# A change to a kernel

A Trainium2 kernel in raw Bass. Each change is traced through the code before it is run; then its result is given, and at the end why.

## The inputs

From the reference program:

~~~python
kernel_name = 'mk_cond_seq_d4_seqx_r4_98c09a'
~~~

The reference program's inputs, by name, type and shape:

~~~text
x: float32 [2, 1024, 256]
cond_1024: float32 [2, 256]
L0_cond_attention_weights: float32 [256, 16]
L0_cond_temperature: float32 [1, 1, 16]
L0_cond_values: float32 [256, 16, 64]
L0_cond_operator: float32 [1024, 256]
L0_cond_ff1: float32 [512, 256]
L0_cond_ff1_bias: float32 [1, 1, 256]
L0_cond_ff2: float32 [256, 256]
L0_cond_ff2_bias: float32 [1, 1, 256]
L0_cond_ln_gamma: float32 [256]
L0_cond_ln_beta: float32 [256]
L1_cond_norm1_w: float32 [256]
L1_cond_film1_w: float32 [256, 512]
L1_cond_film1_b: float32 [512]
L1_cond_q_w: float32 [256, 256]
L1_cond_q_b: float32 [256]
L1_cond_k_w: float32 [256, 256]
L1_cond_k_b: float32 [256]
L1_cond_v_w: float32 [256, 256]
L1_cond_v_b: float32 [256]
L1_cond_proj_w: float32 [256, 256]
L1_cond_proj_b: float32 [256]
L1_cond_norm2_w: float32 [256]
L1_cond_film2_w: float32 [256, 512]
L1_cond_film2_b: float32 [512]
L1_cond_mlp_w1: float32 [256, 1024]
L1_cond_mlp_b1: float32 [1024]
L1_cond_mlp_w2: float32 [1024, 256]
L1_cond_mlp_b2: float32 [256]
L2_cond_ln_g: float32 [256]
L2_cond_ln_b: float32 [256]
L2_cond_Wg: float32 [256, 256]
L2_cond_bg: float32 [256]
L2_cond_Wb: float32 [256, 256]
L2_cond_bb: float32 [256]
L2_cond_Wqkv: float32 [768, 256]
L2_cond_bqkv: float32 [768]
L2_cond_Wp: float32 [256, 256]
L2_cond_bp: float32 [256]
L2_cond_W1: float32 [1024, 256]
L2_cond_b1: float32 [1024]
L2_cond_W2: float32 [256, 1024]
L2_cond_b2: float32 [256]
L3_cond_W_ada: float32 [256, 256]
L3_cond_b_ada: float32 [256]
L3_cond_ln1_g: float32 [256]
L3_cond_ln1_b: float32 [256]
L3_cond_Wqkv: float32 [3072, 256]
L3_cond_qn_g: float32 [64]
L3_cond_qn_b: float32 [64]
L3_cond_kn_g: float32 [64]
L3_cond_kn_b: float32 [64]
L3_cond_Wout: float32 [256, 1024]
L3_cond_mlp_g: float32 [256]
L3_cond_mlp_b: float32 [256]
L3_cond_Wgate: float32 [8, 256]
L3_cond_fc1s: float32 [8, 1024, 256]
L3_cond_b1s: float32 [8, 1024]
L3_cond_fc2s: float32 [8, 256, 1024]
L3_cond_b2s: float32 [8, 256]
~~~

## The kernel

This version passes the check below. Parts that the changes do not touch are left out, as marked.

~~~python
from contextlib import ExitStack
import concourse.bass as bass
from concourse import mybir
F32 = mybir.dt.float32
BF16 = mybir.dt.bfloat16
F32R = mybir.dt.float32r
U32 = mybir.dt.uint32
ALU = mybir.AluOpType
ACT = mybir.ActivationFunctionType
AX = mybir.AxisListType
P = 128
B, S, D = 2, 1024, 256
T = B * S // P
TB = S // P
KF = D // P
C = 512
NC = B * S // C
TC = C // P
H = 16
PASSES = ((0, 0), (0, 1), (1, 0))
# ... lines 21 to 26 left out
    def sem(self, name):
        self.held.append(self.nc.alloc_semaphore(name=name))
        return self.held[-1]
# ... lines 30 to 43 left out
    def sb(self, name, shape, dt=F32):
        return self.ctx.enter_context(self.nc.sbuf_tensor(f"{self.name}_{name}", shape, dt))
    def ps(self, name, shape=(P, C), dt=F32):
        return self.ctx.enter_context(self.nc.psum_tensor(f"{self.name}_{name}", list(shape), dt))
    def sem(self, name):
        return self.sems.sem(f"{self.name}_{name}")
# ... lines 50 to 59 left out
        self.loaded, self.summed, self.read, self.made = (s.sem(f"film_{n}") for n in ("loaded", "summed", "read", "made"))
    def sp_load(self, sp):
        w = self.w
        for kf in range(KF):
# ... lines 64 to 87 left out
                dve.tensor_scalar(g["gain"][:, i, k, :], raw[:, i, k, :], 1.0, nw[i][:, k:k + 1],
                                  ALU.add, ALU.mult).then_inc(self.made, 1)
                dve.tensor_copy(g["shift"][:, i, k, :], raw[:, i, KF + k, :]).then_inc(self.made, 1)
# ... lines 91 to 103 left out
        self.sc = s.sb("later_silu", [P, KF, B])
        self.loaded, self.kept, self.spread, self.silus, self.cols, self.rows, self.step_, self.read = (
            s.sem(f"later_{n}") for n in ("loaded", "kept", "spread", "silu", "col_sums", "row_sums", "step", "read"))
# ... lines 107 to 132 left out
        for i, (wt, v) in enumerate(((self.wgT, condT), (self.wbT, condT), (self.waT, self.sc))):
# ... lines 134 to 170 left out
            self.step(dve, dve.tensor_scalar(g["gain2"][:, k, :], gm[:, k, :], self.lg[:, k:k + 1], None, ALU.mult))
            self.step(dve, dve.scalar_tensor_tensor(g["shift2"][:, k, :], gm[:, k, :], self.lb[:, k:k + 1], bt[:, k, :],
                                                    ALU.mult, ALU.add))
# ... lines 174 to 189 left out
class CentredWeights:
    HD = 64
    NQ = 3 * H * 64
# ... lines 193 to 197 left out
        self.loaded, self.kept, self.totals, self.means, self.centred, self.rounded, self.rest = (
            s.sem(f"centre_{n}") for n in ("loaded", "kept", "totals", "means", "centred", "rounded", "rest"))
# ... lines 200 to 211 left out
    def pool_centre(self, pool, k):
# ... lines 213 to 226 left out
        for i in range(3):
            at = slice(i * 2 * C, (i + 1) * 2 * C)
            hi, lo = (self.g[n][:, k * self.NQ + i * 2 * C:k * self.NQ + (i + 1) * 2 * C] for n in ("w3hi", "w3lo"))
# ... lines 230 to 232 left out
def layer0(nc, sems, g, x, w, w1, w2, w3, nt):
    EPS_ATT, EPS_LN = 1e-30, 1e-6
    FT = H * 64 // P
    with Stage(nc, sems, "l0") as s:
        X, xT = g["X"], g["xT"]
        aw = s.sb("aw", [P, KF, H])
        val = [s.sb(f"val_{n}", [P, KF, H * 64], F32R) for n in ("hi", "lo")]
        op = [s.sb(f"op_{n}", [P, FT, D], F32R) for n in ("hi", "lo")]
        ff1 = s.sb("ff1", [P, 2 * KF, D])
        ff1o = [s.sb(f"ff1o_{n}", [P, KF, D], F32R) for n in ("hi", "lo")]
# ... lines 243 to 248 left out
        cp = [s.sb(f"csum_{n}", [P, KF, C], F32R) for n in ("hi", "lo")]
# ... lines 250 to 257 left out
        ap = [s.sb(f"aT_{n}", [P, 3, C], F32R) for n in ("hi", "lo")]
        oT = s.sb("oT", [P, KF, C])
        oTp = [s.sb(f"oT_{n}", [P, KF, C], F32R) for n in ("hi", "lo")]
# ... lines 261 to 267 left out
        bank = [s.ps(f"bank{i}") for i in range(8)]
# ... lines 269 to 281 left out
        ident = g["ident"]
# ... lines 283 to 308 left out
        NW = 16 * (2 + KF + 1 + 3)
# ... lines 310 to 375 left out
        def _(act):
# ... lines 377 to 390 left out
            for b in range(B):
                act.wait_ge(attmax, b + 1)
                for c in range(S // C):
                    act.activation(att[:, b * S + c * C:b * S + (c + 1) * C], scores[b * 2 + c][0:H, :], ACT.Exp,
                                   bias=nbias[:, b:b + 1], scale=temp[:, 0:1]).then_inc(attexp, 1)
# ... lines 396 to 409 left out
            for c in range(NC):
# ... lines 411 to 433 left out
                for m in range(KF):
                    act.wait_ge(f1s, c * KF + m + 1)
                    act.activation(r1[:, m, :], bank[6 + m][:, :], ACT.Relu, bias=b1[:, m:m + 1]).then_inc(f1c, 1)
# ... lines 437 to 439 left out
        def _(pe):
# ... lines 441 to 499 left out
            for c in range(NC):
# ... lines 501 to 520 left out
                if c == 0:
                    pe.wait_ge(wload, NW)
# ... lines 523 to 546 left out
        def _(dve):
# ... lines 548 to 556 left out
            def csum_lo(c):
                dve.wait_ge(chi, (c + 1) * KF)
                for k in range(KF):
                    dve.tensor_tensor(cp[1][:, k, :], csum[:, k, c * C:(c + 1) * C], cp[0][:, k, :].bitcast(F32),
                                      ALU.subtract).then_inc(clo, 1)
# ... lines 562 to 580 left out
            PIECES = 4
            def rows(c, i):
                w_ = C // PIECES
# ... lines 584 to 602 left out
            dve.tensor_tensor(rhl[32:32 + H, 0, :], att[:, 0:C], rhl[0:H, 0, :].bitcast(F32), ALU.subtract).then_inc(los, 1)
            maxima(1)
            for h in range(2):
                dve.wait_ge(whi, KF + h + 1)
                at = slice(h * FT // 2, (h + 1) * FT // 2)
                dve.tensor_tensor(op[1][:, at, :], op32[:, at, :], op[0][:, at, :].bitcast(F32), ALU.subtract).then_inc(olo, 1)
            dve.wait_ge(whi, KF + 3)
            dve.tensor_tensor(ff1o[1][:, :, :], ff1[:, KF:2 * KF, :], ff1o[0][:, :, :].bitcast(F32), ALU.subtract).then_inc(olo, 1)
# ... lines 611 to 619 left out
            def layernorm(c):
                dve.wait_ge(rstds, c + 1)
                for tt in range(c * TC, (c + 1) * TC):
                    dve.tensor_scalar(X[:, tt, :], res[:, tt, :], mv[:, tt, 0:1], rstd[:, tt:tt + 1],
                                      ALU.subtract, ALU.mult).then_inc(lnd, 1)
            for c in range(NC):
# ... lines 626 to 655 left out
                for m in range(KF):
                    dve.tensor_tensor(oTp[1][:, m, :], oT[:, m, :], oTp[0][:, m, :].bitcast(F32), ALU.subtract).then_inc(ohi, 1)
# ... lines 658 to 667 left out
class NormTurn:
    def __init__(self, s, X, gain, shift, ident, banks, eps, mean=True, bufs=2, name="norm"):
        self.X, self.gain, self.shift, self.ident, self.banks = X, gain, shift, ident, banks
# ... lines 671 to 684 left out
    def dve_stats(self, dve, c):
# ... lines 686 to 688 left out
        for i, t in enumerate(range(c * TC, (c + 1) * TC)):
# ... lines 690 to 704 left out
    def dve_norm(self, dve, c):
# ... lines 706 to 708 left out
        for t in range(TC):
            tt = c * TC + t
            slot = self.slot(c, t)
            if self.mean:
                ins = dve.tensor_scalar(slot, self.X[:, tt, :], self.mv[:, tt, 0:1], self.rstd[:, tt:tt + 1],
                                        ALU.subtract, ALU.mult)
# ... lines 715 to 717 left out
    def pe_turn(self, pe, c):
# ... lines 719 to 721 left out
        for kf in range(KF):
            for t in range(TC):
                mm = pe.transpose(self.banks[kf][:, t * P:(t + 1) * P],
                                  self.slot(c, t)[:, kf * P:(kf + 1) * P], self.ident[:, :])
            mm.then_inc(self.turned, 1)
    def act_scale(self, act, c):
        b = c * C // S
        for kf in range(KF):
            act.wait_ge(self.turned, c * KF + kf + 1)
            act.activation(self.out[:, c % self.bufs, kf, :], self.banks[kf][:, :], ACT.Identity,
                           bias=self.shift[:, kf, b:b + 1], scale=self.gain[:, kf, b:b + 1]).then_inc(self.ready, 1)
    def wait_ready(self, eng, c):
        eng.wait_ge(self.ready, (c + 1) * KF)
class CarriedNorm(NormTurn):
# ... lines 736 to 745 left out
    def attach(self, s, gain, shift, ident, banks, parts=None):
        self.gain, self.shift, self.ident, self.banks = gain, shift, ident, banks
        self.xnB = s.sb("norm_xn", [P, TC, D])
        self.out = s.sb("norm_out", [P, self.bufs, KF, C])
        self.parts = parts
        if parts:
            self.written, self.split = s.sem("norm_written"), s.sem("norm_split")
        return self
    def act_scale_parts(self, act, c):
        b = c * C // S
        if c >= self.bufs:
            act.wait_ge(self.split, (c - self.bufs + 1) * KF)
        for kf in range(KF):
            act.wait_ge(self.turned, c * KF + kf + 1)
            for to, sem in ((self.out[:, c % self.bufs, kf, :], self.written), (self.parts[0][:, c % self.bufs, kf, :], self.ready)):
                act.activation(to, self.banks[kf][:, :], ACT.Identity, bias=self.shift[:, kf, b:b + 1],
                               scale=self.gain[:, kf, b:b + 1]).then_inc(sem, 1)
    def split_low(self, eng, c):
        for kf in range(KF):
            eng.wait_ge(self.ready, c * KF + kf + 1)
            eng.tensor_tensor(self.parts[1][:, c % self.bufs, kf, :], self.out[:, c % self.bufs, kf, :],
                              self.parts[0][:, c % self.bufs, kf, :].bitcast(F32), ALU.subtract).then_inc(self.split, 1)
# ... lines 768 to 772 left out
def columns(ap):
    return ap.rearrange("(k p) -> p k", p=P)
def layer1_qkv(nc, sems, g, w, norm):
    with Stage(nc, sems, "l1qkv") as s:
        full, vf = s.sb("qk", [P, 2 * KF, C]), s.sb("v", [P, TC, D])
        X = g["X"]
        wq, wk, wv = (g[f"l1_{n}"] for n in ("qw", "kw", "vw"))
        st, mv, rstd = s.sb("l0_st", [P, TC, 6]), s.sb("l0_mv", [P, TC, 2]), s.sb("l0_rstd", [P, TC])
        bq, bk = s.sb("bq", [P, KF]), s.sb("bk", [P, KF])
# ... lines 782 to 791 stand in the diff
        SC = float(D) ** -0.5
        @block.sync
        def _(sp):
            sp.dma_start(bq[:, :], columns(w["qb"]), allow_slow_non_contiguous=True).then_inc(loaded, 16)
            sp.dma_start(bk[:, :], columns(w["kb"]), allow_slow_non_contiguous=True).then_inc(loaded, 16)
# ... lines 797 to 803 stand in the diff
            act.wait_ge(loaded, 48)
            act.activation(bqs[:, :], bq[:, :], ACT.Copy, scale=SC).then_inc(scaled, 1)
            act.wait_ge(scaled, 1)
            def qk(c):
                for n, (bias, sc) in enumerate(((bqs, SC), (bk, 1.0))):
                    for m in range(KF):
# ... lines 810 to 822 stand in the diff
        @block.tensor
# ... lines 824 to 847 stand in the diff
        def _(dve):
            last = T - TC
            nt.dve_norm(dve, 1)
            for i in range(TC):
                dve.bn_stats(st[:, i, :], X[:, last + i, :]).then_inc(chain0, 1)
            for i in range(TC):
                dve.wait_ge(chain0, i + 1)
                dve.bn_aggr(mv[:, i, :], st[:, i, :]).then_inc(chain0, 1)
            dve.wait_ge(chain0, 2 * TC)
            dve.tensor_scalar(rstd[:, :], mv[:, :, 1], 1e-6, None, ALU.add).then_inc(chain0, 1)
            dve.wait_ge(chain0, 2 * TC + 1)
            dve.reciprocal(rstd[:, :], rstd[:, :]).then_inc(inverse0, 1)
            nt.dve_stats(dve, 2)
            for i in range(TC):
                dve.scalar_tensor_tensor(X[:, last + i, :], X[:, last + i, :], mv[:, i, 0:1], g["l0_gam"],
                                         ALU.subtract, ALU.mult).then_inc(gained0, 1)
            dve.wait_ge(root0, 1)
            for i in range(TC):
                dve.wait_ge(gained0, i + 1)
                dve.scalar_tensor_tensor(X[:, last + i, :], X[:, last + i, :], rstd[:, i:i + 1], g["l0_bet"],
# ... lines 868 to 876 stand in the diff
                        dve.wait_ge(vl, (c - 1) * TC + t + 1)
                    dve.tensor_tensor(vf[:, t, :], bank[6 + t // 2][:, (t % 2) * D:(t % 2 + 1) * D],
                                      bv[:, :], ALU.add).then_inc(vc, 1)
                for t in range(TC):
                    dve.wait_ge(vc, c * TC + t + 1)
                    dve.tensor_copy(g["vp"][0][:, c * TC + t, :], vf[:, t, :]).then_inc(vh, 1)
            for c in range(NC):
                if c + 2 < NC:
                    nt.dve_norm(dve, c + 2)
                values(c)
                if c == 0:
                    dve.wait_ge(done0, TC)
# ... lines 889 to 897 stand in the diff
                    tt = c * TC + t
                    pool.wait_ge(vh, tt + 1)
                    pool.tensor_tensor(g["vp"][1][:, tt, :], vf[:, t, :], g["vp"][0][:, tt, :].bitcast(F32),
                                       ALU.subtract).then_inc(vl, 1)
def layer1_attention(nc, sems, g, w, nt):
    with Stage(nc, sems, "l1att") as s:
        X, qp, kp, vp, ident = g["X"], g["qp"], g["kp"], g["vp"], g["ident"]
        wp, bp = s.sb("wp", [P, KF, D]), g["l1_bp"]
        prob = s.sb("prob", [P, 2, S])
        pT = [s.sb(f"pT_{n}", [P, 2, TB, C], F32R) for n in ("hi", "lo")]
# ... lines 908 to 912 left out
        (loaded, xbs, scores, maxes, exps, filled, his, emptied, outs, outc, inverse) = (s.sem(n) for n in (
            "loaded", "bias_added", "scores", "maxes", "exps", "ring_filled", "turned_hi", "ring_emptied", "out_sum",
            "out_copied", "inverse"))
# ... lines 916 to 931 left out
        def _(pe):
            use = [0]
            def turn(t):
                pe.wait_ge(exps, t + 1)
                for half in range(2):
                    if use[0] >= 2:
                        pe.wait_ge(emptied, use[0] - 1)
                    for i in range(TC):
                        mm = pe.transpose(ring[use[0] % 2][:, i * P:(i + 1) * P],
                                          prob[:, t % 2, (half * TC + i) * P:(half * TC + i + 1) * P], ident[:, :])
                    mm.then_inc(filled, 1)
                    use[0] += 1
            def mix(gr):
# ... lines 945 to 948 left out
                for m in range(KF):
                    for k in range(TB):
                        for i, (x, y) in enumerate(PASSES):
# ... lines 952 to 967 left out
            for t in range(T + 1):
                if t < T:
# ... lines 970 to 972 left out
                    for c in range(S // C):
                        for kf in range(KF):
                            for i, (x, y) in enumerate(PASSES):
# ... lines 976 to 985 left out
        def _(dve):
            use, added = [0], {}
            def empty(t):
                for half in range(2):
                    dve.wait_ge(his, 2 * t + half + 1)
                    dve.tensor_tensor(place(1, t, half), ring[use[0] % 2][:, :].rearrange("p (k q) -> p k q", k=TC),
                                      place(0, t, half).bitcast(F32), ALU.subtract).then_inc(emptied, 1)
# ... lines 993 to 1023 left out
        def _(act):
            def high(t):
                for half in range(2):
# ... lines 1027 to 1030 left out
                    act.activation(place(0, t, half), ring[use % 2][:, :].rearrange("p (k q) -> p k q", k=TC),
                                   ACT.Copy).then_inc(his, 1)
            for t in range(T + 1):
                if t >= 1:
                    high(t - 1)
                if t < T:
# ... lines 1037 to 1039 left out
                    act.activation(prob[:, t % 2, :], score[t % 2][:, :], ACT.Exp, bias=nmax[:, t:t + 1],
# ... lines 1041 to 1044 left out
                if t >= 1 and t % TC == 0:
# ... lines 1046 to 1048 left out
                    for m in range(KF):
                        act.wait_ge(outs, gr * KF + m + 1)
                        act.activation(oT[:, m, :], ob[m][:, :], ACT.Copy).then_inc(outc, 1)
def layer1_mlp(nc, sems, g, w, w2nd, norm, nxt):
    F = 4 * D // P
    with Stage(nc, sems, "l1mlp") as s:
        X = g["X"]
# ... lines 1056 to 1059 left out
        yp = [s.sb(f"y_{n}", [P, 2, F, C], F32R) for n in ("hi", "lo")]
        w1p = [s.sb(f"w1_{n}", [P, KF, 4 * D], F32R) for n in ("hi", "lo")]
        w2p = [s.sb(f"w2_{n}", [P, F, D], F32R) for n in ("hi", "lo")]
        xp = [s.sb(f"x_{n}", [P, 2, KF, C], F32R) for n in ("hi", "lo")]
        bank = [s.ps(f"bank{i}") for i in range(8)]
        nt = norm.attach(s, g["gain"][:, 1], g["shift"][:, 1], g["ident"], bank[0:2])
        xbs, ups, upc, yhs, yls, downs, downc, whs, wls, xhs, xls = (s.sem(n) for n in (
# ... lines 1067 to 1069 left out
        wloaded, loaded = [s.sem(f"w{i + 1}_loaded") for i in range(2)], s.sem("biases_loaded")
# ... lines 1071 to 1088 left out
        def _(pool):
            pool.wait_ge(loaded, 32)
            for c in range(NC):
                if c >= 2:
                    pool.wait_ge(downs, (c - 1) * 2)
                for j in range(F):
                    n = c * F + j
                    pool.wait_ge(yhs, n + 1)
                    pool.tensor_tensor(yp[1][:, c % 2, j, :], y[:, n % 4, :], yp[0][:, c % 2, j, :].bitcast(F32),
                                       ALU.subtract).then_inc(yls, 1)
# ... lines 1099 to 1101 left out
        def _(act):
            def high(quads):
                for q in quads:
                    src, hi, lo = quarters[q]
                    if q >= 2:
                        act.wait_ge(wloaded[q // 4], 16)
                    act.activation(hi, src, ACT.Copy).then_inc(whs, 1)
# ... lines 1109 to 1113 left out
            for c in range(NC):
# ... lines 1115 to 1117 left out
                for j in range(F):
# ... lines 1119 to 1124 left out
                    act.activation(y[:, n % 4, :], bank[2 + n % 4][:, :], ACT.Gelu, bias=b1[:, j:j + 1]).then_inc(upc, 1)
# ... lines 1126 to 1128 left out
        def _(pe):
            nt.pe_turn(pe, 0)
            def down(c):
                pe.wait_ge(yls, (c + 1) * F)
                pe.wait_ge(wls, 6)
# ... lines 1134 to 1143 left out
            for c in range(NC):
# ... lines 1145 to 1147 left out
                for j in range(F):
                    n = c * F + j
                    if n == 0 or n == F // 2:
                        pe.wait_ge(first_lo if n == 0 else wls, 2)
# ... lines 1152 to 1163 left out
        def _(dve):
            def split(c):
# ... lines 1166 to 1170 left out
                for kf in range(KF):
                    dve.wait_ge(xhs, c * KF + kf + 1)
                    dve.tensor_tensor(xp[1][:, c % 2, kf, :], nt.out[:, c % 2, kf, :], xp[0][:, c % 2, kf, :].bitcast(F32),
                                      ALU.subtract).then_inc(xls, 1)
# ... lines 1175 to 1180 left out
            def low(quads, made):
                for q in quads:
                    src, hi, lo = quarters[q]
                    dve.wait_ge(whs, q + 1)
                    dve.tensor_tensor(lo, src, hi.bitcast(F32), ALU.subtract).then_inc(made, 1)
# ... lines 1186 to 1211 left out
def load_head_part(sp, tiles, parts, n, part, hd, loaded):
    (K, Q), (q, k) = tiles, parts
    p_, c = divmod(part, 2)
    r = slice(c * hd, (c + 1) * hd)
    sp.dma_start(Q[r, p_, :].bitcast(F32), q[p_, n, :, :]).then_inc(loaded, 16)
    sp.dma_start(K[r, p_, :].bitcast(F32), k[p_, n, :, c * C:(c + 1) * C]).then_inc(loaded, 16)
class Heads:
# ... lines 1219 to 1222 left out
        self.V, self.out, self.ident, self.hd, self.vscale = V, out, ident, hd, vscale
        self.pending = pending
        self.K, self.Q = ([t, s.sb(n, shape, F32R)] for t, n, shape in zip(tiles, "KQ", ([P, 2, C], [P, 2, S])))
        self.vs = s.sb("vs", [P, 2, TB, hd])
# ... lines 1227 to 1233 left out
        self.loaded = [s.sem(f"loaded{i}") for i in range(2)]
# ... lines 1235 to 1262 left out
        for sem, value in self.pending:
# ... lines 1264 to 1278 left out
    def pe_program(self, pe):
# ... lines 1280 to 1291 left out
        def turn(g):
            pe.wait_ge(self.scaled, g + 1)
# ... lines 1294 to 1322 left out
    def empty(self, eng, g, half):
# ... lines 1324 to 1332 left out
        else:
            eng.activation(dst, src, ACT.Copy).then_inc(self.emptied_a, 1)
# ... lines 1335 to 1349 left out
    def act_program(self, act):
        def ocopy(n):
            act.wait_ge(self.outs, n + 1)
            self.need(act, self.stored[n % 2], 32 * (n // 2))
            act.activation(self.osb[:, n % 2, :], self.ob[n % 2][:, :], ACT.Copy).then_inc(self.ocopied, 1)
# ... lines 1355 to 1367 left out
    def pool_program(self, pool):
        for g in range(TB * self.N):
            q = g % 4
            pool.wait_ge(self.invs, g + 1)
            pool.tensor_scalar(self.prob[:, q, :], self.prob[:, q, :], self.inv[:, q:q + 1], self.vscale,
                               ALU.mult, ALU.mult).then_inc(self.scaled, 1)
# ... lines 1374 to 1383 left out
class NarrowPairs:
# ... lines 1385 to 1396 left out
        self.vs = s.sb("vs", [P, self.SLOTS, 2, TB, self.mw])
# ... lines 1398 to 1401 left out
        self.shift = s.sb("shift", [P, 4 * TB])
# ... lines 1403 to 1405 left out
        self.loaded = [s.sem(f"loaded{i}") for i in range(self.SLOTS)]
# ... lines 1407 to 1420 left out
    def sp_program(self, sp):
# ... lines 1422 to 1435 left out
        def place_shift(m):
            u = m % self.SLOTS
            sp.wait_ge(self.turned, m + 1)
            for h in range(2):
                for q in range(4):
                    r, row = 32 * q + h * 2 * TB, 64 * h + self.SPLIT
                    sp.dma_start(self.Q[u][row:row + 2, :].bitcast(F32).rearrange("a (t q w) -> a t q w", t=TB, q=4)[:, :, q, :],
                                 self.shift[r:r + 2 * TB, :]).then_inc(self.shifted, 16)
        for sem, value in self.pending:
# ... lines 1445 to 1468 left out
    def pe_program(self, pe):
# ... lines 1470 to 1496 left out
        def mix(m, k, part):
# ... lines 1498 to 1504 left out
            for h in range(2):
                for c in range(2):
                    r = self.mw * (2 * h + c)
                    mm = pe.matmul(self.ob[r:r + self.mw, at:at + w], self.vs[:, m % self.SLOTS, h, k, :],
# ... lines 1509 to 1527 left out
    def dve_program(self, dve):
        for m in self.TURNS:
            for k in range(TB):
# ... lines 1531 to 1533 left out
                if not self.there(mr):
                    continue
# ... lines 1536 to 1540 left out
                if tr == TB - 1:
# ... lines 1542 to 1544 left out
                    parts = self.parts_nm[:, :].rearrange("p (h a t) -> p h a t", h=2, a=2)
                    dve.tensor_copy(parts[:, :, 0, :], nm).then_inc(self.high, 1)
                    dve.wait_ge(self.high, mr + 1)
                    dve.tensor_tensor(parts[:, :, 1, :], nm, parts[:, :, 0, :].bitcast(F32), ALU.subtract).then_inc(self.split, 1)
                    dve.wait_ge(self.split, mr + 1)
                    self.need(dve, self.shifted, 8 * 16 * mr)
                    dve.transpose(self.shift[:, :], self.parts_nm[:, :].bitcast(F32)).then_inc(self.turned, 1)
        for c in range(NC // B):
            self.first.dve_divide(dve, c)
    def act_program(self, act):
        def ocopy(m):
            act.wait_ge(self.mixed, TB * (m + 1))
            self.need(act, self.stored[m % 2], 16 * self.STORES * (m // 2))
            act.activation(self.osb[:, m % 2, :], self.ob[:, :], ACT.Copy).then_inc(self.ocopied, 1)
        for m in self.TURNS:
            for k in range(TB):
                g = TB * m + k
                for h in (1, 0):
                    if h == 0 and k == self.LAG - 1 and self.there(m - 1):
                        ocopy(m - 1)
                    if not self.there(m):
                        continue
# ... lines 1567 to 1573 left out
    def pool_program(self, pool):
        for u in range(self.SLOTS):
            pool.memset(self.vs[:, u, :, :, :], 1.0 / self.vscale).then_inc(self.constants, 1)
        for m in range(self.N):
# ... lines 1578 to 1583 left out
            for h in range(2):
                ins = pool.tensor_copy(self.vs[:, m % self.SLOTS, h, :, 0:self.hd], self.V[:, 2 * m + h, :, :])
            ins.then_inc(self.staged, 1)
def layer2_qkv(nc, sems, g, w, norm):
    HD = D // H
    with Stage(nc, sems, "l2qkv") as s:
        X, V, wT = g["X"], g["V2"], g["w2qkvT"]
        wv_ = wT[:, :].rearrange("p (k m c) -> p k c m", k=KF, c=3)
        bc, br = g["bc2"], g["br2"]
        full = s.sb("full", [P, 2, 4, C])
# ... lines 1594 to 1606 stand in the diff
        @block.sync
        def _(sp):
            for c in range(NC):
                b, at = c * C // S, c * C % S
                if c >= 2:
                    m = c - 2
                    sp.wait_ge(ones, 2 * (m + 1))
                    load_pair(sp, (g["l2K"][m], g["l2Q"][m]), g["q2k2"], m, HD, early)
                for n in range(4):
                    qk, m = divmod(n, KF)
                    for part, (src, made) in enumerate(((hi, his), (lo, los))):
                        sp.wait_ge(made, c * 4 + n + 1)
                        h0 = b * H + m * (P // HD)
                        sp.dma_start(g["q2k2"][qk][h0:h0 + P // HD, part, :, at:at + C],
                                     src[:, c % 2, n, :].bitcast(F32)).then_inc(stored, 16)
                if c + 1 < NC:
                    sp.wait_ge(stored, (c + 1) * 8 * 16)
            sp.wait_ge(early, 2 * 8 * 16)
# ... lines 1625 to 1646 stand in the diff
                    act.wait_ge(sums, c * 4 + n + 1)
                    if n == 0 and c >= 2:
                        act.wait_ge(los, (c - 1) * 4)
                    act.activation(full[:, c % 2, n, :], bank[2 + n][:, :], ACT.Identity,
                                   bias=bc[:, m, i:i + 1]).then_inc(fulls, 1)
            for c in range(NC):
# ... lines 1653 to 1659 stand in the diff
        @block.tensor
# ... lines 1661 to 1697 stand in the diff
        def _(dve):
            nt.dve_norm(dve, 1)
            nt.dve_stats(dve, 3)
            bv = br[:, 2:3 * D:3].rearrange("p (h d) -> p h d", h=H)
            def split(c):
                b = c * C // S
                if c >= 2:
                    dve.wait_ge(stored, (c - 1) * 8 * 16)
                for n in range(4):
                    dve.wait_ge(fulls, c * 4 + n + 1)
                    dve.tensor_copy(hi[:, c % 2, n, :], full[:, c % 2, n, :]).then_inc(his, 1)
                    dve.wait_ge(his, c * 4 + n + 1)
                    dve.tensor_tensor(lo[:, c % 2, n, :], full[:, c % 2, n, :], hi[:, c % 2, n, :].bitcast(F32),
                                      ALU.subtract).then_inc(los, 1)
                for t in range(TC):
                    dve.wait_ge(vs, c * 2 + t // 2 + 1)
                    dve.tensor_tensor(V[:, b * H:(b + 1) * H, (c * TC + t) % TB, :],
                                      bank[6 + t // 2][:, (t % 2) * D:(t % 2 + 1) * D].rearrange("p (h d) -> p h d", h=H),
                                      bv, ALU.add).then_inc(vc, 1)
            for c in range(NC):
                if c + 2 < NC:
                    nt.dve_norm(dve, c + 2)
                split(c)
def heads_stage(nc, sems, g, name, form, parts, V, out, hd, vscale, side, tiles, pending, first=None):
    with Stage(nc, sems, name) as s:
        heads = form(s, parts, V, out, g["ident"], hd, vscale, tiles, pending)
# ... lines 1724 to 1740 left out
class HeadsToTokens:
    J = H * 64 // P
    PIECES, LOADS = J * D // C, 4
    def __init__(self, sems, g, out):
        self.out, self.raw, self.wT = out, g["o3T"], g["w3oT"]
        self.parts = [g["w3o_hi"], g["w3o_lo"]]
        self.loaded = [sems.sem(f"l3o_loaded{c}") for c in range(NC)]
        self.high, self.split = sems.sem("l3o_weights_hi"), sems.sem("l3o_weights_lo")
# ... lines 1749 to 1753 left out
    def pool_split(self, pool, i):
        at = slice(i * C, (i + 1) * C)
        pool.tensor_copy(self.parts[0][:, at], self.wT[:, at]).then_inc(self.high, 1)
        pool.wait_ge(self.high, i + 1)
        pool.tensor_tensor(self.parts[1][:, at], self.wT[:, at], self.parts[0][:, at].bitcast(F32), ALU.subtract).then_inc(self.split, 1)
def project_out(nc, sems, g, name, o):
    J, W = o.J, 32
    with Stage(nc, sems, name) as s:
        X, ident = g["X"], g["ident"]
        parts = [s.sb(f"oT_{n}", [P, 2, J, C], F32R) for n in ("hi", "lo")]
        xT = s.sb("xT", [P, 2, KF, C])
        wg, byexpert = s.sb("wgate", [P, KF, W]), s.sb("by_expert", [P, C])
        bank = [s.ps(f"bank{i}") for i in range(4)]
# ... lines 1767 to 1784 left out
        def _(act):
            def copy(c):
                for kf in range(KF):
# ... lines 1788 to 1790 left out
                    act.activation(xT[:, c % 2, kf, :], tb[kf][:, :], ACT.Copy).then_inc(xcopied, 1)
            for c in range(NC):
# ... lines 1793 to 1795 left out
                for j in range(J):
                    act.activation(parts[0][:, c % 2, j, :], o.raw[:, c % 2, j, :], ACT.Copy).then_inc(his, 1)
# ... lines 1798 to 1801 left out
        def _(pe):
            def turn(c):
# ... lines 1804 to 1806 left out
                for kf in range(KF):
                    for t in range(TC):
                        mm = pe.transpose(tb[kf][:, t * P:(t + 1) * P], X[:, c * TC + t, kf * P:(kf + 1) * P], ident[:, :])
# ... lines 1810 to 1815 left out
            pe.wait_ge(o.split, o.PIECES)
            for c in range(NC):
                for t in range(TC):
# ... lines 1819 to 1821 left out
                    for j in range(J):
                        if t == 0:
                            pe.wait_ge(los, c * J + j + 1)
                        for p_, (x, y) in enumerate(PASSES):
                            mm = pe.matmul(bank[n % 4][:, (t % 2) * D:(t % 2 + 1) * D], parts[x][:, c % 2, j, t * P:(t + 1) * P],
                                           o.parts[y][:, j * D:(j + 1) * D], start=j == 0 and p_ == 0, stop=j == J - 1 and p_ == 2)
# ... lines 1828 to 1838 left out
            for t in range(TC):
                mm = pe.transpose(tb[0][:, t * P:(t + 1) * P], byexpert[:, t * P:(t + 1) * P], ident[:, :])
            mm.then_inc(back, 1)
        @block.vector
        def _(dve):
            def low(c):
                for j in range(J):
# ... lines 1846 to 1848 left out
                    dve.tensor_tensor(parts[1][:, c % 2, j, :], o.raw[:, c % 2, j, :], parts[0][:, c % 2, j, :].bitcast(F32),
                                      ALU.subtract).then_inc(los, 1)
# ... lines 1851 to 1864 left out
class ResultsL2:
    HD, J = D // H, KF
# ... lines 1867 to 1877 left out
        self.loaded, self.inv_loaded = ([sems.sem(f"l2o_{n}{c}") for c in range(NC)] for n in ("loaded", "inverses_loaded"))
# ... lines 1879 to 1886 left out
    def pool_bias(self, pool):
        X = self.g["X"]
# ... lines 1889 to 1919 left out
class NormTurnParts(NormTurn):
    def __init__(self, *args, **kw):
        super().__init__(*args, **kw)
        s, name = args[0], kw.get("name", "norm")
        self.parts = [s.sb(f"{name}_{n}", [P, self.bufs, KF, C], F32R) for n in ("hi", "lo")]
        self.written, self.split = s.sem(f"{name}_written"), s.sem(f"{name}_split")
    def act_scale(self, act, c):
        b = c * C // S
        if c >= self.bufs:
            act.wait_ge(self.split, (c - self.bufs + 1) * KF)
        for kf in range(KF):
            act.wait_ge(self.turned, c * KF + kf + 1)
            for to, sem in ((self.out[:, c % self.bufs, kf, :], self.written), (self.parts[0][:, c % self.bufs, kf, :], self.ready)):
                act.activation(to, self.banks[kf][:, :], ACT.Identity, bias=self.shift[:, kf, b:b + 1],
                               scale=self.gain[:, kf, b:b + 1]).then_inc(sem, 1)
    def dve_split(self, dve, c):
        for kf in range(KF):
            dve.wait_ge(self.written, c * KF + kf + 1)
            dve.wait_ge(self.ready, c * KF + kf + 1)
            dve.tensor_tensor(self.parts[1][:, c % self.bufs, kf, :], self.out[:, c % self.bufs, kf, :],
                              self.parts[0][:, c % self.bufs, kf, :].bitcast(F32), ALU.subtract).then_inc(self.split, 1)
    def wait_split(self, eng, c):
        eng.wait_ge(self.split, (c + 1) * KF)
def layer3_qkv(nc, sems, g, w, o):
    HD, W = 64, H * 64
    OUT, LATER = {1: 2, 5: 3}, {2: 1, 6: 2, 10: 3}
    J, wo, eps = o.J, g["w2pT"], 1e-5
    with Stage(nc, sems, "l3qkv") as s:
        X, wp, ident = g["X"], (g["w3hi"], g["w3lo"]), g["ident"]
        tb = s.ps("turns", (P, W))
        sumb = [s.ps(f"{n}_sum", (P, W)) for n in ("q", "k", "v")]
        nt = NormTurnParts(s, X, g["gain3"], g["shift3"], ident, [tb[:, kf * C:(kf + 1) * C] for kf in range(KF)], 1e-5)
        qk = s.sb("qk", [P, 2, 2 * W])
        hi, lo = s.sb("hi", [P, 2, W], F32R), s.sb("lo", [P, 2, W], F32R)
# ... lines 1954 to 1959 left out
        full = s.sb("full", [P, 2, W])
        early = s.sem("first_head")
        (sums, copied, squared, vs, vc, ch, inverse, root, normed, turned, fulls, his, los) = (s.sem(n) for n in (
# ... lines 1963 to 1969 left out
        def _(sp):
            o.sp_results(sp, 1)
            o.sp_inverses(sp, 1)
            for tt in range(T):
                b, at = tt // TB, tt % TB * P
                sp.wait_ge(vc, tt + 1)
# ... lines 1976 to 1988 left out
        def _(pe):
# ... lines 1990 to 2013 left out
            for tt in range(T):
# ... lines 2015 to 2017 left out
                for j in range(6):
# ... lines 2019 to 2021 left out
                    if tt >= 1 and half == 0:
                        if i < 2:
                            pe.wait_ge(squared, (tt - 1) * 2 + i + 1)
                        else:
                            pe.wait_ge(vc, tt)
# ... lines 2027 to 2031 left out
                    if half:
                        mm.then_inc(sums if i < 2 else vs, 1)
# ... lines 2034 to 2036 left out
                    if j == 1 and tt in OUT:
                        pe.wait_ge(vc, tt)
# ... lines 2039 to 2101 left out
        def _(dve):
# ... lines 2103 to 2107 left out
            def scaled(tt, i):
# ... lines 2109 to 2198 left out
        def _(pool):
            pool.memset(heps[:, :], 1e-5).then_inc(epsd, 1)
            def shift(c):
# ... lines 2202 to 2221 left out
        self.w1T = [sb(f"moe_w1T_{n}", [P, 2, KF * 4 * D], F32R) for n in ("hi", "lo")]
        self.w2T = [sb(f"moe_w2T_{n}", [P, 2, F * D], F32R) for n in ("hi", "lo")]
        self.loaded = [[sems.sem(f"moe_w{m + 1}_loaded{i}") for i in range(2)] for m in range(2)]
        self.high = [sems.sem(f"moe_w{m + 1}_hi") for m in range(2)]
        self.split = [sems.sem(f"moe_w{m + 1}_lo") for m in range(2)]
# ... lines 2227 to 2230 left out
        to = dst[:, e % 2, :].rearrange("p (k n) -> p k n", n=self.w[src].shape[2])
# ... lines 2232 to 2246 left out
def layer3_experts(nc, sems, g, w, out, ew):
# ... lines 2248 to 2253 left out
    with Stage(nc, sems, "choose") as s:
        X, ident = g["X"], g["ident"]
        bank = [s.ps(f"bank{i}") for i in range(6)]
# ... lines 2257 to 2290 left out
        gp = [s.sb(f"gT_{n}", [P, 2, KF, CAP], F32R) for n in ("hi", "lo")]
        res = spare[:, 1, :].rearrange("p (u h d) -> p u h d", u=2, h=CT)
        yp = [s.sb(f"y_{n}", [P, 2, F, CAP], F32R) for n in ("hi", "lo")]
# ... lines 2294 to 2463 left out
        def _(act):
# ... lines 2465 to 2473 left out
            for t in range(T):
                act.activation(xn[:, t, :], X[:, t, :], ACT.Identity, bias=nmean[:, t:t + 1],
                               scale=rstd[:, t:t + 1]).then_inc(normed, 1)
            def tokens(e):
# ... lines 2478 to 2481 left out
                for kf in range(KF):
                    for to, sem in ((gT[:, e % 2, kf, :], gts), (gp[0][:, e % 2, kf, :], ghs)):
                        act.activation(to, tb[:, kf * CAP:(kf + 1) * CAP], ACT.Identity,
                                       bias=g["mlpb"][:, kf:kf + 1], scale=g["mlpg"][:, kf:kf + 1]).then_inc(sem, 1)
            tokens(0)
            act.wait_ge(bl, 16 * 2 * E)
            for e in range(E):
                for q in range(PAIRS):
                    act.wait_ge(ups, e * PAIRS + q + 1)
                    for j in (2 * q, 2 * q + 1):
# ... lines 2492 to 2495 left out
                        if j % 2:
                            if e >= 2 and q == 0:
                                act.wait_ge(downs, e - 1)
                            act.activation(yp[0][:, e % 2, j, :], up_sum, ACT.Gelu_apprx_tanh,
                                           bias=b1[:, e, j:j + 1]).then_inc(yodd, 1)
# ... lines 2501 to 2508 left out
        def _(dve):
# ... lines 2510 to 2530 left out
            def norm(k):
# ... lines 2532 to 2587 left out
            def indices(e):
                p_ = part[:, e % 2, :, :]
# ... lines 2590 to 2658 left out
        def sb(ctx, name, shape, dt=F32):
            g[name] = ctx.enter_context(nc.sbuf_tensor(name, shape, dt))
        g = {}
        sb(always, "X", [P, T, D])
        sb(always, "ident", [P, P])
        sb(always, "condT", [P, KF, B])
        sb(always, "gain", [P, 2, KF, B])
        sb(always, "shift", [P, 2, KF, B])
# ... lines 2667 to 2701 left out
                        g[name] = [c2.enter_context(nc.sbuf_tensor(f"l1_{name}_{n}", shape, F32R)) for n in ("hi", "lo")]
# ... lines 2703 to 2711 left out
                        sb(qkv3, "w3hi", [P, KF * 3 * H * 64], F32R)
                        sb(qkv3, "w3lo", [P, KF * 3 * H * 64], F32R)
# ... lines 2714 to 2752 left out
~~~

## The check

Each version is built for the chip and then run in the instruction-level simulator with its race detector on. The run must end, and the outputs must be finite and agree with the reference within bounds. A version can fail by a data race, a semaphore race, a deadlock, NaN or inf, wrong values, a read of memory that it has not written, or a refusal by the build. The simulator fills memory that was never written with NaN and refuses most reads of bytes that still belong to an earlier tile. The race detector takes semaphore waits and drains, with what follows from them, as order. Queue order serves between TensorE's matmuls and transposes, except in the row-tile case below; on another engine it does not order a compute instruction's write after an earlier compute instruction's read, whatever the distance. It also counts as data races, when nothing orders them, two engines on one PSUM bank and 32-partition quadrant, reads included; two matmuls from different row tiles of one tiling mode into one bank and quadrant; and two Pool instructions in which different Q7 cores both read or both write the same 16 partitions, the cores being counted from each operand's start partition. A wait on an engine's compute instruction covers its earlier compute instructions. Most reads of SBUF or PSUM bytes last written under another tensor's name are refused, padding included.

## Change 1, to the kernel above

~~~diff
--- before.py
+++ after.py
@@ -782,10 +782,13 @@
         bqs = s.sb("bqs", [P, KF])
         bv = s.sb("bv", [P, D])
         bank = [s.ps(f"bank{i}") for i in range(8)]
-        nt = norm.attach(s, g["gain"][:, 0], g["shift"][:, 0], g["ident"], bank[0:2])
+        xparts = [s.sb(f"x_{n}", [P, 2, KF, C], F32R) for n in ("hi", "lo")]
+        wparts = [s.sb(f"w_{n}", [P, 3, KF, D], F32R) for n in ("hi", "lo")]
+        whs, wls, qh, kh = (s.sem(n) for n in ("weights_hi", "weights_lo", "q_hi", "k_hi"))
+        nt = norm.attach(s, g["gain"][:, 0], g["shift"][:, 0], g["ident"], bank[0:2], xparts)
         chain0, inverse0, root0, gained0, done0 = (s.sem(f"l0_{n}") for n in ("chain", "inverse", "root", "gained", "done"))
-        loaded, scaled, qks, qkc, vs, vc, qkh, qkl, vh, vl = (s.sem(n) for n in (
-            "loaded", "bias_scaled", "qk_sum", "qk_copied", "v_sum", "v_copied", "qk_hi", "qk_lo", "v_hi", "v_lo"))
+        loaded, scaled, qks, qkc, vs, vc, qkl, vh, vl = (s.sem(n) for n in (
+            "loaded", "bias_scaled", "qk_sum", "qk_copied", "v_sum", "v_copied", "qk_lo", "v_hi", "v_lo"))
         def qk_part(part, c, i):
             return g["qp" if i < KF else "kp"][part][:, i % KF, c * C:(c + 1) * C]
         block = s.block()
@@ -797,7 +800,9 @@
             sp.dma_start(bv[:, :], rows(w["vb"])).then_inc(loaded, 16)
         @block.scalar
         def _(act):
-            nt.act_scale(act, 0)
+            nt.act_scale_parts(act, 0)
+            for n, wt in enumerate((wq, wk, wv)):
+                act.activation(wparts[0][:, n], wt[:, :, :], ACT.Copy).then_inc(whs, 1)
             act.wait_ge(inverse0, 1)
             act.activation(rstd[:, :], rstd[:, :], ACT.Sqrt).then_inc(root0, 1)
             nt.act_root(act, 2)
@@ -810,13 +815,16 @@
                         act.wait_ge(qks, c * 4 + n * KF + m + 1)
                         if c >= 1:
                             act.wait_ge(qkl, (c - 1) * 4 + n * KF + m + 1)
+                        if n == 0:
+                            act.activation(qk_part(0, c, m), bank[2 + m][:, :], ACT.Identity,
+                                           bias=bias[:, m:m + 1], scale=sc).then_inc(qh, 1)
                         act.activation(full[:, n * KF + m, :], bank[2 + n * KF + m][:, :], ACT.Identity,
                                        bias=bias[:, m:m + 1], scale=sc).then_inc(qkc, 1)
             for c in range(NC):
                 if c >= 1:
                     act.wait_ge(vs, c * 2)
                 if c + 1 < NC:
-                    nt.act_scale(act, c + 1)
+                    nt.act_scale_parts(act, c + 1)
                 if c == 1:
                     nt.act_root(act, 3)
                 qk(c)
@@ -824,24 +832,37 @@
         def _(pe):
             nt.pe_turn(pe, 0)
             for c in range(NC):
-                nt.wait_ready(pe, c)
+                if c == 0:
+                    pe.wait_ge(nt.written, KF)
                 if c + 1 < NC:
                     nt.pe_turn(pe, c + 1)
+                if c >= 1:
+                    pe.wait_ge(nt.split, (c + 1) * KF)
                 for n, wt in enumerate((wq, wk)):
                     for m in range(KF):
                         if c >= 1:
                             pe.wait_ge(qkc, (c - 1) * 4 + n * KF + m + 1)
                         for kf in range(KF):
-                            mm = pe.matmul(bank[2 + n * KF + m][:, :], wt[:, kf, m * P:(m + 1) * P],
-                                           nt.out[:, c % 2, kf, :], start=kf == 0, stop=kf == KF - 1)
+                            if c == 0:
+                                mm = pe.matmul(bank[2 + n * KF + m][:, :], wt[:, kf, m * P:(m + 1) * P],
+                                               nt.out[:, c % 2, kf, :], start=kf == 0, stop=kf == KF - 1)
+                                continue
+                            for p_, (x, y) in enumerate(PASSES):
+                                mm = pe.matmul(bank[2 + n * KF + m][:, :], wparts[x][:, n, kf, m * P:(m + 1) * P],
+                                               nt.parts[y][:, c % 2, kf, :], start=kf == 0 and p_ == 0,
+                                               stop=kf == KF - 1 and p_ == 2)
                         mm.then_inc(qks, 1)
+                if c == 0:
+                    pe.wait_ge(wls, 3)
+                    pe.wait_ge(nt.split, KF)
                 for t in range(TC):
                     if c >= 1 and t % 2 == 0:
                         pe.wait_ge(vc, (c - 1) * TC + t + 2)
                     for kf in range(KF):
-                        mm = pe.matmul(bank[6 + t // 2][:, (t % 2) * D:(t % 2 + 1) * D],
-                                       nt.out[:, c % 2, kf, t * P:(t + 1) * P], wv[:, kf, :],
-                                       start=kf == 0, stop=kf == KF - 1)
+                        for p_, (x, y) in enumerate(PASSES):
+                            mm = pe.matmul(bank[6 + t // 2][:, (t % 2) * D:(t % 2 + 1) * D],
+                                           nt.parts[x][:, c % 2, kf, t * P:(t + 1) * P], wparts[y][:, 2, kf, :],
+                                           start=kf == 0 and p_ == 0, stop=kf == KF - 1 and p_ == 2)
                     if t % 2:
                         mm.then_inc(vs, 1)
         @block.vector
@@ -868,9 +889,11 @@
                                          ALU.mult, ALU.add).then_inc(done0, 1)
             dve.wait_ge(loaded, 48)
             def values(c):
-                for i in range(2 * KF):
+                for i in range(KF, 2 * KF):
                     dve.wait_ge(qkc, c * 4 + i + 1)
-                    dve.tensor_copy(qk_part(0, c, i), full[:, i, :]).then_inc(qkh, 1)
+                    dve.tensor_copy(qk_part(0, c, i), full[:, i, :]).then_inc(kh, 1)
+                if c + 1 < NC:
+                    nt.split_low(dve, c + 1)
                 for t in range(TC):
                     dve.wait_ge(vs, c * 2 + t // 2 + 1)
                     if c >= 1:
@@ -889,9 +912,17 @@
                     nt.dve_stats(dve, 3)
         @block.gpsimd
         def _(pool):
+            for n, wt in enumerate((wq, wk, wv)):
+                pool.wait_ge(whs, n + 1)
+                pool.tensor_tensor(wparts[1][:, n], wt[:, :, :], wparts[0][:, n].bitcast(F32), ALU.subtract).then_inc(wls, 1)
+            nt.split_low(pool, 0)
             for c in range(NC):
                 for i in range(2 * KF):
-                    pool.wait_ge(qkh, c * 4 + i + 1)
+                    if i < KF:
+                        pool.wait_ge(qh, c * KF + i + 1)
+                    else:
+                        pool.wait_ge(kh, c * KF + i - KF + 1)
+                    pool.wait_ge(qkc, c * 4 + i + 1)
                     pool.tensor_tensor(qk_part(1, c, i), full[:, i, :], qk_part(0, c, i).bitcast(F32),
                                        ALU.subtract).then_inc(qkl, 1)
                 for t in range(TC):
@@ -1594,13 +1625,7 @@
         hi, lo = s.sb("hi", [P, 2, 4, C], F32R), s.sb("lo", [P, 2, 4, C], F32R)
         ones, early = s.sem("k_ones"), s.sem("first_pairs")
         bank = [s.ps(f"bank{i}") for i in range(8)]
-        NW, NX = KF * 3 * D, 2 * KF * C
-        free = g["w3hi"][:, :], g["w3lo"][:, :]
-        wparts = [f[:, 0:NW] for f in free]
-        wparts = [x.rearrange("p (k c m) -> p k c m", k=KF, c=3) for x in wparts]
-        xparts = [f[:, NW:NW + NX].rearrange("p (u k c) -> p u k c", u=2, k=KF) for f in free]
-        whs, wls = s.sem("weights_hi"), s.sem("weights_lo")
-        nt = norm.attach(s, g["gain2"], g["shift2"], g["ident"], bank[0:2], xparts)
+        nt = norm.attach(s, g["gain2"], g["shift2"], g["ident"], bank[0:2])
         sums, fulls, his, los, stored, vs, vc = (s.sem(n) for n in (
             "qk_sum", "qk_full", "qk_hi", "qk_lo", "stored", "v_sum", "v_copied"))
         block = s.block()
@@ -1625,22 +1650,13 @@
         g["l2_pending"] = [(stored, NC * 8 * 16)]
         @block.gpsimd
         def _(pool):
-            for k in range(KF):
-                pool.wait_ge(whs, k + 1)
-                pool.tensor_tensor(wparts[1][:, k], wv_[:, k], wparts[0][:, k].bitcast(F32), ALU.subtract).then_inc(wls, 1)
-            nt.split_low(pool, 0)
-            pool.wait_ge(nt.split, KF)
             for u in range(NarrowPairs.SLOTS):
                 for h in range(2):
                     pool.memset(g["l2K"][u][64 * h + 32:64 * h + 64, :].bitcast(F32), 1.0).then_inc(ones, 1)
                     pool.wait_ge(ones, 2 * u + h + 1)
-            for c in range(1, NC):
-                nt.split_low(pool, c)
         @block.scalar
         def _(act):
-            nt.act_scale_parts(act, 0)
-            for k in range(KF):
-                act.activation(wparts[0][:, k], wv_[:, k], ACT.Copy).then_inc(whs, 1)
+            nt.act_scale(act, 0)
             def qk(c):
                 for n in range(4):
                     i, m = divmod(n, KF)
@@ -1653,7 +1669,7 @@
                 if c >= 1:
                     act.wait_ge(vs, c * 2)
                 if c + 1 < NC:
-                    nt.act_scale_parts(act, c + 1)
+                    nt.act_scale(act, c + 1)
                 if c == 0:
                     nt.act_root(act, 3)
                 qk(c)
@@ -1661,37 +1677,24 @@
         def _(pe):
             nt.pe_turn(pe, 0)
             for c in range(NC):
-                if c == 0:
-                    pe.wait_ge(nt.written, KF)
+                nt.wait_ready(pe, c)
                 if c + 1 < NC:
                     nt.pe_turn(pe, c + 1)
-                if c >= 1:
-                    pe.wait_ge(nt.split, (c + 1) * KF)
                 for n in range(4):
                     i, m = divmod(n, KF)
                     if c >= 1:
                         pe.wait_ge(fulls, (c - 1) * 4 + n + 1)
                     for kf in range(KF):
-                        if c == 0:
-                            mm = pe.matmul(bank[2 + n][:, :], wv_[:, kf, i, m * P:(m + 1) * P],
-                                           nt.out[:, c % 2, kf, :], start=kf == 0, stop=kf == KF - 1)
-                            continue
-                        for p_, (x, y) in enumerate(PASSES):
-                            mm = pe.matmul(bank[2 + n][:, :], wparts[x][:, kf, i, m * P:(m + 1) * P],
-                                           nt.parts[y][:, c % 2, kf, :], start=kf == 0 and p_ == 0,
-                                           stop=kf == KF - 1 and p_ == 2)
+                        mm = pe.matmul(bank[2 + n][:, :], wv_[:, kf, i, m * P:(m + 1) * P],
+                                       nt.out[:, c % 2, kf, :], start=kf == 0, stop=kf == KF - 1)
                     mm.then_inc(sums, 1)
-                if c == 0:
-                    pe.wait_ge(wls, KF)
-                    pe.wait_ge(nt.split, KF)
                 for t in range(TC):
                     if c >= 1 and t % 2 == 0:
                         pe.wait_ge(vc, (c - 1) * TC + t + 2)
                     for kf in range(KF):
-                        for p_, (x, y) in enumerate(PASSES):
-                            mm = pe.matmul(bank[6 + t // 2][:, (t % 2) * D:(t % 2 + 1) * D],
-                                           nt.parts[x][:, c % 2, kf, t * P:(t + 1) * P], wparts[y][:, kf, 2, :],
-                                           start=kf == 0 and p_ == 0, stop=kf == KF - 1 and p_ == 2)
+                        mm = pe.matmul(bank[6 + t // 2][:, (t % 2) * D:(t % 2 + 1) * D],
+                                       nt.out[:, c % 2, kf, t * P:(t + 1) * P], wv_[:, kf, 2, :],
+                                       start=kf == 0, stop=kf == KF - 1)
                     if t % 2:
                         mm.then_inc(vs, 1)
         @block.vector
~~~

### Trace

1. The hunks, in order.
 - layer1_qkv allocations: `xparts` (two [128,2,2,512] F32R, 8 KiB per partition each) and `wparts` (two [128,3,2,256] F32R, 6 KiB each). New semaphores `whs, wls, qh, kh`; `qkh` goes. `norm.attach` gets `xparts`, which creates `norm_written` and `norm_split`.
 - ACT head: `act_scale_parts(act, 0)`, then three copies into `wparts[0]`, each raising `whs`.
 - ACT `qk`: for n == 0 an extra activation writes `qp` hi from banks 2 and 3 and raises `qh`. The loop uses `act_scale_parts(act, c + 1)`.
 - PE: chunk 0 Q/K stays fp32 behind `written`; later Q/K and every V use three passes over `nt.parts` and `wparts`, behind `nt.split` and `wls`.
 - DVE `values(c)`: copies only K hi (`kh`), then runs `nt.split_low(dve, c + 1)`.
 - Pool: three weight subtractions (`wls`), `nt.split_low(pool, 0)`, then lo parts behind `qh`/`kh` and `qkc`.
 - layer2_qkv: the split parts living in `w3hi`/`w3lo` are removed, with their ACT, Pool and PE work; plain `act_scale` and `wait_ready` return.

2. Space: 2·8 + 2·6 = 28 KiB more per partition in layer 1. The context allocations that share this stage are partly left out, so the total cannot be formed. Layer 2 only borrowed existing tensors, so nothing is freed there.

3. Operands. Pool reads only SBUF, `wt`, `wparts[0]`, `out`, `parts[0]` and `full` among it. The new ACT writes go from PSUM to SBUF, or from SBUF to SBUF. The V output is 256 fp32 columns, so a matmul writes half a bank, and the new passes keep one `start` per column group (`kf == 0 and p_ == 0`). Two V groups share bank 6 but run one after the other: the second `start` clears the bits, not the first group's data, and the first is already complete. The Trainium skill's PSUM page says `first_mm` clears bits over the zero region and not data, so this closes.

4. Are `wparts` written before being read? ACT raises `whs` to 1, 2, 3. Pool waits `whs, n + 1` and raises `wls` to 3. PE executes `pe.wait_ge(wls, 3)` at c == 0 before its first read. The hi parts are covered through Pool's own wait on `whs`. Closed.

5. Bank reuse in layer 1. Each of banks 0 and 1 is read by two activations, for `written` and then `ready`. PE waits only `written >= 2` before `pe_turn(1)`; the last `parts[0]` read of bank 1 comes after that increment. Any guard would be in lines 719 to 721, which are left out. Nothing printed decides this point.

6. Q/K hi and lo, by count. For c=0 ACT raises `qh` 1, `qkc` 1, `qh` 2, `qkc` 2, `qkc` 3, 4. DVE takes `qkc` 3 and 4 and raises `kh` 1, 2. Pool takes `qh` 1, 2 and `kh` 1, 2, and raises `qkl` 1 to 4. At c=1 ACT waits `qkl` 1 to 4 before overwriting `full` slot by slot. Pool's lo for K follows `kh`, so DVE's read is covered as well. At c=3 the last values are `qh` 8, `kh` 8, `qkl` 16. Closed.

7. Slots of `out` and `parts`. Chunk 2 reuses slot 0. ACT at c=1 waits `vs >= 2`, meaning chunk 0's V matmuls are done and PE's earlier matmuls with them, and then `split >= (2-2+1)*2 = 2`. `parts[1]` slot 0 is rewritten by DVE after `ready >= 5`, which follows that `vs` wait. The PE reads are therefore covered. The `split >= 2` count deserves its own step.

8. Who raises `nt.split`? `split_low` ends in `.then_inc(self.split, 1)`. Pool calls it for chunk 0 (two increments); DVE calls it for chunks 1, 2, 3 (two each). In the removed layer 2 code Pool did all four. PE at c == 0 runs `pe.wait_ge(nt.split, KF)`, value 2, meant for Pool's pair. Can DVE's first pair arrive before Pool's?

9. DVE's path to `split_low(dve, 1)`, inside `values(0)`: it waits `chain0`, `root0`, `gained0`, `loaded 48`, then `qkc` 3 and 4, then `ready` 3 and 4.
 - `root0` is raised by ACT after `inverse0`; Pool is not involved.
 - `qkc` 3, 4 come from ACT `qk(0)`, which waits `qks` 3, 4; the `qkl` wait stands under `if c >= 1`.
 - `qks` comes from PE's fp32 matmuls, behind only `written >= 2` and `pe_turn(1)`.
 - `ready` 3, 4 come from `act_scale_parts(act, 1)`, whose `split` wait stands under `if c >= self.bufs`; with two slots, c=1 skips it.
 No printed wait on this path goes back to a Pool instruction.

10. Pool's path to `split_low(pool, 0)`: `whs` 1 to 3, three subtractions, `ready` 1, 2. It waits for nothing of DVE's split. The two pairs of increments are therefore unordered. After `wls` reaches 3, Pool may still be in chunk 0's split while DVE takes the semaphore to 2, and PE's wait passes.

11. Could `wls >= 3` rescue PE's wait? It covers Pool's instructions up to the third weight subtraction; `split_low(pool, 0)` stands after those in Pool's program. It does not. Could DVE's `vs` wait hold DVE back? It stands after `nt.split_low(dve, c + 1)` in `values(0)`, so it comes too late.

12. Consequence: `pe.wait_ge(nt.split, 2)` can be met by Pool's two, DVE's two, or one of each. V of chunk 0 then reads `nt.parts[1][:, 0]` possibly before Pool wrote it. ACT's `split >= 2` at c=1 has the same count, but it first waits `vs >= 2`, behind the same weak PE wait. The count for c=1, `split >= 4`, needs all four and is sound unless chunk 2's pair arrives early; chunk 2's pair stands in `values(1)` behind `qkc` 7 and 8, which follow PE's wait for 4.

13. Deadlock? PE c=1 needs `split` 4: Pool's pair plus DVE's in `values(0)`, which stands before DVE's `vs` wait. ACT at c=2 needs `split >= 4`, likewise given. At c=3 `if c + 1 < NC` stops the split and PE's last wait is 8 = 2 + 6. No cycle appears.

14. Layer 2 after the removal: `wait_ready(pe, c)` covers `out`; ACT's `vs, c * 2` before `act_scale(act, c + 1)` protects the slot, at c=1 `vs >= 2` for slot 0. Pool keeps the memsets and `ones` counts 1 to 8; SP's waits of 2 and 4 match the first four. `wls`, `split` and `whs` have no printed reader left there. Closed.

15. Ranking. The shared `norm_split` is ambiguous by construction, whatever the timing: two engines' unordered increments can meet one wait of 2. The possible early read of `parts[1]` is its effect. Unprinted bank guards and space remain lesser doubts. The forecast is a semaphore race on `norm_split` at PE's chunk 0 wait in layer 1.

Verdict before the run: it fails with a semaphore race (chance of passing: 9 in 100).

### Result

The version failed with a semaphore race.

~~~text
SemaphoreRace: DVE (I-2417) increments semaphore 123:l1qkv_norm_split from 2 to 3 and is not ordered after PE (I-2142)'s wait for it >= 2, which can be met by Pool (I-2550) (incremented it to 1), Pool (I-2552) (incremented it to 2) and also by Pool (I-2550) (incremented it to 1) and this update: on hardware the wait may pass after either.
~~~

## Trying a fix

Steps 8 to 12 found it: Pool's I-2550 and I-2552 are chunk 0's pair, PE's I-2142 stands behind `pe.wait_ge(nt.split, KF)`, and DVE's I-2417, 2 to 3, starts `split_low(dve, 1)`. DVE must first wait for Pool's pair.

~~~diff
--- before.py
+++ after.py
@@ -894,4 +894,5 @@
                     dve.tensor_copy(qk_part(0, c, i), full[:, i, :]).then_inc(kh, 1)
                 if c + 1 < NC:
+                    dve.wait_ge(nt.split, (c + 1) * KF)
                     nt.split_low(dve, c + 1)
                 for t in range(TC):
~~~

DVE's first increment now follows both of Pool's, so a wait for 2 can only mean chunk 0's pair; the waits for 4, 6 and 8 then count in order. Pool's chunk 0 split needs only `whs` and `ready`, both from ACT, so the new wait closes no cycle; at later chunks DVE waits on its own earlier increments. No space is added. A second fault hidden behind the first, in bank guards not printed, is the remaining risk. Chance of passing: 85 in 100.

The patched version passed the check.

The pass confirms the cause: with DVE held behind Pool's pair, no race is reported, though the patched version was not run on a chip. It is a cure. It gives up only the freedom of DVE's chunk 1 split to run before Pool's chunk 0 split is complete. From c == 1 the added wait orders DVE only behind its own earlier increments, so it is not needed there. No other printed place needs the same mend.

## Why change 1 failed

The rule comes from the message: a wait for a count is a race when an increment outside that count can help to meet it in place of one that it counted and is ordered neither after the wait nor after the increments that it counted. Before the change `layer1_qkv` had no `norm_split`, and in `layer2_qkv` Pool alone raised it, chunk by chunk.

A chip could be harmed: the Trainium skill's overview says engines run in parallel and synchronise only through semaphores, so V of chunk 0 could read `parts[1]` for kf = 1 before Pool wrote it. Not run on a chip.

The trace in hindsight. Steps 8 to 11 decided it, and they hold. Step 12 names the mixture that the message reports, one increment from each engine, among its possibilities. The patched version passes with one wait added, so the space doubt of step 2 and the bank doubt of step 5 are closed for the simulator. Both had rested on left-out lines. Step 5 goes too far with "Nothing printed decides this point": the `layer2_qkv` code that change 1 removes waits for `written` and then turns chunk 1 into banks 0 and 1 in the same way, and the version with it passed the check.

To carry over. When work that raises one counting semaphore is divided between two engines, check for each wait whether an increment that it does not count can arrive before those that it counts. Order such an increment after the wait or after the counted increments, or give each engine its own semaphore.
